# A change to a kernel

A Trainium2 kernel in Tile for eight cores. Each change is traced through the code before it is run; then its result is given, and at the end why.

## The inputs

From the reference program:

~~~python
kernel_name = 'mk_decoder_postln_d1_seqx_r4_5d1401'
~~~

The reference program's inputs, by name, type and shape, before any split over the cores:

~~~text
x: bfloat16 [32, 112, 256]
ctx_1024: bfloat16 [32, 375, 256]
L0_attn_Wq: bfloat16 [256, 256]
L0_attn_bq: bfloat16 [256]
L0_attn_Wk: bfloat16 [256, 256]
L0_attn_bk: bfloat16 [256]
L0_attn_Wv: bfloat16 [256, 256]
L0_attn_bv: bfloat16 [256]
L0_attn_Wo: bfloat16 [256, 256]
L0_attn_bo: bfloat16 [256]
L0_xattn_in_proj_weight: bfloat16 [768, 256]
L0_xattn_in_proj_bias: bfloat16 [768]
L0_xattn_out_proj_weight: bfloat16 [256, 256]
L0_xattn_out_proj_bias: bfloat16 [256]
L0_xattn_lambda_q1: bfloat16 [8]
L0_xattn_lambda_k1: bfloat16 [8]
L0_xattn_lambda_q2: bfloat16 [8]
L0_xattn_lambda_k2: bfloat16 [8]
L0_ffn_gate_w: bfloat16 [8, 256]
L0_ffn_w1: bfloat16 [8, 1024, 256]
L0_ffn_w2: bfloat16 [8, 256, 1024]
L0_ffn_w3: bfloat16 [8, 1024, 256]
~~~

## The kernel

This version passes the check below.

~~~python
import numpy as np
import concourse.bass as bass
import concourse.tile as tile
from concourse import mybir
from concourse.dve_ops import TENSOR_MUL_SAT
from concourse.libnrt import PhysicalAddress, get_dma_mask_from_physical, logical_to_physical_core_id
BF = mybir.dt.bfloat16
F32 = mybir.dt.float32
ALU = mybir.AluOpType
ACT = mybir.ActivationFunctionType
AX = mybir.AxisListType
NB, T, D, S = 4, 112, 256, 375
NT = NB * T
NS = NB * S
E, F = 8, 1024
EPS = 1e-5
N_ARMS = 128
def input_shard_spec():
    m = ("core_a", "core_b", "hbm")
    return {"x": (m, None, None), "ctx_1024": (m, None, None)}
def _const_table():
    t = np.zeros((128, 4 + 2 + 128 + 128), np.float32)
    r = np.arange(128)
    for j in range(4):
        t[:, j] = (r % 32) // 8 == j
    for j in range(2):
        t[:, 4 + j] = (r % 32) // 16 == j
    t[:, 6:134] = np.eye(128)
    t[:, 134:] = np.triu(np.ones((128, 128)), 1)
    return t
def kernel(tc, ins, outs):
    nc = tc.nc
    table = nc.inline_tensor(_const_table())
    with tc.sbuf_pool(name="top", bufs=1) as top:
        flag = top.tile([1, 1], mybir.dt.int32, name="flag")
        decoder(tc, ins, outs, table, flag)
        again = nc.values_load(flag[0:1, 0:1], min_val=0, max_val=1)
        with tc.If(again > 0):
            decoder(tc, ins, outs, table, None)
def decoder(tc, ins, outs, table, flag):
    nc = tc.nc
    safe = flag is None
    x, ctx = ins["x"], ins["ctx_1024"]
    out = outs[0]
    V, A, G, PE = nc.vector, nc.scalar, nc.gpsimd, nc.tensor
    with (
        tc.sbuf_pool(name="per", bufs=1) as sp,
        tc.sbuf_pool(name="wk", bufs=2) as wk,
    ):
        at_cm = tc.sbuf_pool(name="at", bufs=1)
        at = at_cm.__enter__()
        def load_t(dst, src):
            if not safe:
                nc.sync.dma_start_transpose(out=dst, in_=src)
                return
            rows, cols = src.shape
            with tc.psum_pool(name="ld", bufs=2) as lp:
                for lo in range(0, rows, 128):
                    m = min(128, rows - lo)
                    nat = wk.tile([128, 1024], BF, name="nat", bufs=1)
                    nc.sync.dma_start(out=nat[:m, 0:cols], in_=src[lo:lo + m, :])
                    for k in range(cols // 128):
                        pt = lp.tile([128, 128], BF, name="pt")
                        PE.transpose(pt[:, :m], nat[:m, k * 128:(k + 1) * 128], ident[:m, :m])
                        V.tensor_copy(dst[:, k, lo:lo + m], pt[:, :m])
        def tload(name, src, cols):
            t = at.tile([128, 2, cols], BF, name=name)
            load_t(t[:], src)
            return t
        ident = sp.tile([128, 128], BF, name="ident")
        if safe:
            nc.gpsimd.dma_start(out=ident[:], in_=table[:, 6:134])
        xflat = x[:, :, :].flatten_outer_dims()
        cflat = ctx[:, :, :].flatten_outer_dims()
        xT = tload("xT", xflat, NT)
        WqT = tload("WqT", ins["L0_attn_Wq"][:, :], 256)
        WkT = tload("WkT", ins["L0_attn_Wk"][:, :], 256)
        WvT = tload("WvT", ins["L0_attn_Wv"][:, :], 256)
        ipT = tload("ipT", ins["L0_xattn_in_proj_weight"][:, :], 768)
        ctxT = at.tile([128, 2, 1504], BF, name="ctxT")
        load_t(ctxT[:, :, 0:1488], cflat[0:1488, :])
        WoT = tload("WoT", ins["L0_attn_Wo"][:, :], 256)
        ctail = tload("ctail", cflat[1484:1500, :], 16)
        opT = tload("opT", ins["L0_xattn_out_proj_weight"][:, :], 256)
        def expert(pool, e):
            ts = [pool.tile([128, *sh], BF, name=f"{n}T{e}") for n, sh in (("w1", (2, F)), ("w3", (2, F)), ("w2", (8, D)))]
            for t, n in zip(ts, ("w1", "w3", "w2")):
                load_t(t[:], ins["L0_ffn_" + n][e, :, :])
            return ts
        wT = [expert(sp, e) for e in range(E - 1)]
        bcol = sp.tile([128, 4, 2], BF, name="bcol")
        ipb = ins["L0_xattn_in_proj_bias"]
        nc.scalar.dma_start(out=bcol[:, 0], in_=ins["L0_attn_bq"][:].rearrange("(g p) -> p g", p=128))
        nc.scalar.dma_start(out=bcol[:, 1], in_=ins["L0_attn_bk"][:].rearrange("(g p) -> p g", p=128))
        xn = at.tile([T, NB, D], BF, name="xn")
        nc.scalar.dma_start(out=xn[:], in_=x[:, :, :].rearrange("b t d -> t b d"))
        nc.scalar.dma_start(out=bcol[:, 2:4], in_=ipb[0:512].rearrange("(j g p) -> p j g", p=128, j=2))
        brow = sp.tile([128, 4, D], BF, name="brow")
        cmask = sp.tile([128, 6], F32, name="cmask")
        nc.gpsimd.dma_start(out=cmask[:], in_=table[:, 0:6])
        nc.gpsimd.dma_start(out=brow[:, 0], in_=ins["L0_attn_bv"][:].partition_broadcast(128))
        nc.gpsimd.dma_start(out=brow[:, 2], in_=ins["L0_attn_bo"][:].partition_broadcast(128))
        if not safe:
            nc.gpsimd.dma_start(out=ident[:], in_=table[:, 6:134])
        nc.gpsimd.dma_start(out=brow[:, 1], in_=ipb[512:768].partition_broadcast(128))
        nc.gpsimd.dma_start(out=brow[:, 3], in_=ins["L0_xattn_out_proj_bias"][:].partition_broadcast(128))
        def fill(ap, v, eng=G):
            eng.memset(ap, v)
        bcf = sp.tile([128, 4, 2], F32, name="bcf")
        V.tensor_copy(bcf[:, 0:2], bcol[:, 0:2])
        V.tensor_copy(bcf[:, 2:4], bcol[:, 2:4])
        bkm = sp.tile([128, 2], F32, name="bkm")
        V.tensor_scalar(out=bkm[:], in0=cmask[:, 4:6], scalar1=bcf[:, 1, 1:2], scalar2=None, op0=ALU.mult)
        Vs = at.tile([T, NB, 16, 17], BF, name="Vs")
        Vc = at.tile([128, NB * 3, 16, 17], BF, name="Vc")
        NE = 6
        ebuf = [at.tile([128, 2 * 448 + 16], BF, name=f"eb{i}") for i in range(NE + 4)]
        qT = at.tile([128, 2, NT + 16], BF, name="qT")
        Kbd = [at.tile([128, 2, NT], BF, name=f"Kbd{g}") for g in range(2)]
        KcT = at.tile([128, 2, 1504], BF, name="KcT")
        Qbd = at.tile([128, 2, 4, NT], BF, name="Qbd")
        xres = at.tile([T, NB, D], BF, name="xres")
        x1b = at.tile([T, NB, D], BF, name="x1b")
        x1r = at.tile([T, NB, D], BF, name="x1r")
        x1T = at.tile([128, 2, NT], BF, name="x1T")
        x2b = sp.tile([128, NB, D], BF, name="x2b")
        sid = sp.tile([128, NB, E], F32, name="sid")
        x2T = sp.tile([128, 2, NT], BF, name="x2T")
        gT = sp.tile([128, 2, E], BF, name="gT")
        rall = sp.tile([T, NB, 48], F32, name="rall")
        mhalf = sp.tile([T, 1], F32, name="mhalf")
        fill(mhalf[:], -0.5)
        one = sp.tile([T, 1], F32, name="one")
        fill(one[:], 1.0)
        eps = sp.tile([T, 1], F32, name="eps")
        fill(eps[:], EPS)
        fill(qT[:, :, NT:], 0.0)
        for i in range(NE + 4):
            fill(ebuf[i][:, 896:], 0.0)
        fill(Vs[:, :, :, 16:17], 1.0)
        fill(Vc[:, :, :, 16:17], 1.0)
        fill(KcT[:, :, 1500:], 0.0)
        fill(ctxT[:, :, 1500:], 0.0)
        fill(x2b[96:], 0.0)
        fill(sid[96:], 0.0)
        ones = sp.tile([T, 128], BF, name="ones")
        fill(ones[:], 1.0)
        iota = sp.tile([128, 2 * NT], mybir.dt.float16, name="iota")
        G.iota(iota[:], pattern=[[1, 2 * NT]], base=1, channel_multiplier=0, allow_small_or_imprecise_dtypes=True)
        for b in range(NB):
            G.tensor_tensor(out=xres[:, b], in0=xn[:, b], in1=brow[:T, 2], op=ALU.add)
        ectr = [0]
        def next_e():
            t = ebuf[ectr[0] % NE]
            ectr[0] += 1
            return t
        def ln_stats(r):
            st = wk.tile([T, 6], F32, name="st", bufs=4)
            mv = wk.tile([T, 2], F32, name="mv", bufs=4)
            rs = wk.tile([T, 1], F32, name="rs", bufs=4)
            V.bn_stats(out=st[:], in_=r)
            V.bn_aggr(out=mv[:], in_=st[:])
            V.tensor_scalar(out=mv[:, 1:2], in0=mv[:, 1:2], scalar1=EPS, scalar2=None, op0=ALU.add)
            G.tensor_tensor(out=rs[:], in0=mv[:, 1:2], in1=mhalf[:], op=ALU.pow)
            return mv, rs
        def ln(r, ob):
            ln_apply(r, ob, *ln_stats(r))
        def ln_apply(r, ob, mv, rs):
            V.tensor_scalar(out=ob, in0=r, scalar1=mv[:, 0:1], scalar2=rs[:, 0:1], op0=ALU.subtract, op1=ALU.mult)
        with tc.psum_pool(name="ps", bufs=1) as pp:
            edge = [0]
            def ms(shape, dt=F32):
                if edge[0]:
                    return wide(shape, dt)
                return pp.tile(shape, dt, name="x", bufs=2)
            def wide(shape, dt=F32):
                return pp.tile(shape, dt, name="sc", bufs=3)
            def sc():
                return pp.tile([128, 2, 512], F32, name="sc", bufs=3)
            def transpose_tokens(src, dst, al=None):
                pt = (al or ms)([128, 2, T], BF)
                for k in range(2):
                    PE.transpose(pt[:, k, :], src[:, k * 128:(k + 1) * 128], ident[:T, :T])
                V.tensor_copy(dst, pt[:])
            def warm(n):
                p = sc()
                for _ in range(n):
                    PE.matmul(p[:, 0, 0:448], wz[:, 0:128], wz[:], start=True, stop=True)
            wz = at.tile([128, 448], BF, name="wz")
            V.memset(wz[:], 0.0)
            warm(8)
            pq = sc()
            for g in range(2):
                for k in range(2):
                    PE.matmul(pq[:, g, 0:NT], WqT[:, k, g * 128:(g + 1) * 128], xT[:, k, :], start=k == 0, stop=k == 1)
            for g in range(2):
                A.activation(qT[:, g, 0:NT], pq[:, g, 0:NT], ACT.Identity, bias=bcf[:, 0, g:g + 1])
            pk = [ms([128, NT]) for _ in range(2)]
            for g in range(2):
                for k in range(2):
                    PE.matmul(pk[g][:], WkT[:, k, g * 128:(g + 1) * 128], xT[:, k, :], start=k == 0, stop=k == 1)
            V.scalar_tensor_tensor(
                out=Kbd[0][:], in0=pk[0][:].unsqueeze(1).broadcast_to([128, 2, NT]), scalar=bcf[:, 1, 0:1],
                in1=cmask[:, 4:6].unsqueeze(2).broadcast_to([128, 2, NT]), op0=ALU.add, op1=ALU.mult,
            )
            for i in range(2):
                A.activation(Kbd[1][:, i], pk[1][:], ACT.Identity, bias=bkm[:, i:i + 1], scale=cmask[:, 4 + i:5 + i])
            warm(6)
            def self_scores(b):
                es = []
                for g in range(2):
                    for h2 in range(2):
                        if (g * 2 + h2) % 2 == 0:
                            e = ebuf[(b * 2 if b < 2 else NE + (b - 2) * 2) + g]
                        p = sc()
                        for q in range(2):
                            rows = slice(64 * h2 + 32 * q, 64 * h2 + 32 * q + 32)
                            PE.matmul(p[:, q, 0:224], qT[rows, g, b * T:b * T + 128], Kbd[g][rows, :, b * T:(b + 1) * T], start=True, stop=True)
                        A.activation(e[:T, h2 * 448:(h2 + 1) * 448].rearrange("p (q n) -> p q n", q=2), p[:T, :, 0:224], ACT.Exp, scale=1.0 / 16)
                    es.append(e)
                return es
            def out_proj(o, w, res, al=None, held=False):
                al = al or ms
                oT = wk.tile([128, 2, T], BF, name="oT", bufs=4)
                transpose_tokens(o, oT[:], al)
                yield 1
                p = al([T, D])
                for k in range(2):
                    PE.matmul(p[:], oT[:, k, :], w[:, k, :], start=k == 0, stop=k == 1 and not held)
                if held:
                    PE.matmul(p[:], ident[:T, :T], res, start=False, stop=True)
                    return p
                r = wk.tile([T, D], F32, name="r", bufs=4)
                V.tensor_tensor(out=r[:], in0=p[:], in1=res, op=ALU.add)
                return r
            def self_av(b, es):
                o = at.tile([T, D], BF, name=f"os{b}")
                av = pp.tile([128, 16, 17], F32, name="x", bufs=2)
                first = True
                for g in range(2):
                    for blk in range(4):
                        for j in range(2):
                            h = g * 8 + blk * 2 + j
                            off = blk * 224 + j * 112
                            PE.matmul(av[:, h], es[g][:T, off:off + 128], Vs[:, b, h, :], start=first, stop=True, skip_group_check=True)
                            first = False
                V.reciprocal(rall[:, b, 32:48], av[:T, :, 16])
                V.tensor_tensor(
                    out=o[:].rearrange("p (h d) -> p h d", d=16), in0=av[:T, :, 0:16],
                    in1=rall[:, b, 32:48].unsqueeze(2).broadcast_to([T, 16, 16]), op=ALU.mult,
                )
                return o
            def self_out(b, o, al=None):
                r = yield from out_proj(o[:], WoT, xres[:, b], al)
                mv, rs = ln_stats(r[:])
                yield -3
                ln_apply(r[:], x1b[:, b], mv, rs)
                yield 1
                transpose_tokens(x1b[:, b], x1T[:, :, b * T:(b + 1) * T], al)
                G.tensor_tensor(out=x1r[:, b], in0=x1b[:, b], in1=brow[:T, 3], op=ALU.add)
                yield 1
                p = (al or ms)([128, 2, T])
                for g in range(2):
                    for k in range(2):
                        PE.matmul(p[:, g], ipT[:, k, g * 128:(g + 1) * 128], x1T[:, k, b * T:(b + 1) * T], start=k == 0, stop=k == 1)
                for g in range(2):
                    V.scalar_tensor_tensor(
                        out=Qbd[:, g, :, b * T:(b + 1) * T],
                        in0=p[:, g].unsqueeze(1).broadcast_to([128, 4, T]), scalar=bcf[:, 2, g:g + 1],
                        in1=cmask[:, 0:4].unsqueeze(2).broadcast_to([128, 4, T]), op0=ALU.add, op1=ALU.mult,
                    )
                yield 1
            def self_v(b2):
                p = sc()
                for i in range(2):
                    b = b2 * 2 + i
                    for k in range(2):
                        PE.matmul(p[:T, i, 0:D], xT[:, k, b * T:(b + 1) * T], WvT[:, k, :], start=k == 0, stop=k == 1)
                for i in range(2):
                    V.tensor_tensor(
                        out=Vs[:, b2 * 2 + i, :, 0:16], in0=p[:T, i, 0:D].rearrange("p (h d) -> p h d", d=16),
                        in1=brow[:T, 0].rearrange("p (h d) -> p h d", d=16), op=ALU.add,
                    )
            def ctx_keys(j):
                p = sc()
                for g in range(2):
                    for k in range(2):
                        PE.matmul(p[:, g, 0:500], ipT[:, k, 256 + g * 128:256 + (g + 1) * 128], ctxT[:, k, j * 500:(j + 1) * 500], start=k == 0, stop=k == 1)
                for g in range(2):
                    A.activation(KcT[:, g, j * 500:(j + 1) * 500], p[:, g, 0:500], ACT.Identity, bias=bcf[:, 3, g:g + 1])
            def ctx_values(u):
                p = sc()
                for i in range(2):
                    for k in range(2):
                        PE.matmul(p[:, i, 0:D], ctxT[:, k, (u + i) * 125:(u + i) * 125 + 128], ipT[:, k, 512:768], start=k == 0, stop=k == 1)
                V.tensor_tensor(
                    out=Vc[:, u:u + 2, :, 0:16], in0=p[:, :, 0:D].rearrange("p i (h d) -> p i h d", d=16),
                    in1=brow[:, 1].rearrange("p (h d) -> p h d", d=16).unsqueeze(1).broadcast_to([128, 2, 16, 16]), op=ALU.add,
                )
            def run(gen):
                for _ in gen:
                    pass
            def soft_rows(p, n, scale, blocks):
                m = wk.tile([T, 1], F32, name="rs", bufs=4)
                V.tensor_reduce(out=m[:], in_=p, axis=AX.X, op=ALU.max)
                V.tensor_scalar(out=m[:], in0=m[:], scalar1=-scale, scalar2=None, op0=ALU.mult)
                e = ebuf[0]
                A.activation(e[:T, 0:n], p, ACT.Exp, bias=m[:], scale=scale)
                c = n // blocks
                pt = wide([128, 3, 128], BF)
                for i in range(blocks):
                    PE.transpose(pt[:c, i, 0:T], e[:T, i * c:(i + 1) * c], ident[:T, :T])
                et = ebuf[1][:, 0:384].rearrange("p (i t) -> p i t", i=3)
                V.tensor_copy(et[:c, 0:blocks, 0:T], pt[:c, 0:blocks, 0:T])
                return et
            def safe_self(b):
                o = at.tile([T, D], BF, name=f"os{b}")
                for h in range(16):
                    g, blk, j = h // 8, h % 8 // 2, h % 2
                    rows = slice(32 * blk, 32 * blk + 32)
                    p = wide([T, T])
                    PE.matmul(p[:], Kbd[g][rows, j, b * T:(b + 1) * T], qT[rows, g, b * T:(b + 1) * T], start=True, stop=True)
                    et = soft_rows(p[:], T, 1.0 / 16, 1)
                    av = ms([T, 17])
                    PE.matmul(av[:], et[:T, 0, 0:T], Vs[:, b, h, :], start=True, stop=True)
                    r = rall[:, b, 32 + h:33 + h]
                    V.reciprocal(r, av[:, 16:17])
                    V.tensor_scalar(out=o[:, h * 16:(h + 1) * 16], in0=av[:, 0:16], scalar1=r, scalar2=None, op0=ALU.mult)
                return o
            def safe_cross(b):
                o = ob[b] = wk.tile([T, D], BF, name="o")
                for h in range(16):
                    g, blk = h // 8, h % 8 // 2
                    rows = slice(32 * blk, 32 * blk + 32)
                    part = wk.tile([T, 16], F32, name="part")
                    for i in range(2):
                        p = wide([T, S])
                        PE.matmul(p[:], Qbd[rows, g, h % 2 * 2 + i, b * T:(b + 1) * T], KcT[rows, g, b * S:(b + 1) * S], start=True, stop=True)
                        et = soft_rows(p[:], S, 8.0 ** -0.5, 3)
                        av = ms([T, 17])
                        for c in range(3):
                            PE.matmul(av[:], et[:125, c, 0:T], Vc[:125, b * 3 + c, h, :], start=c == 0, stop=c == 2)
                        r = rall[:, b, h * 2 + i:h * 2 + i + 1]
                        V.reciprocal(r, av[:, 16:17])
                        V.tensor_tensor(out=r, in0=r, in1=cf[:T, i:i + 1], op=ALU.mult)
                        if i == 0:
                            V.tensor_scalar(out=part[:], in0=av[:, 0:16], scalar1=r, scalar2=None, op0=ALU.mult)
                        else:
                            V.scalar_tensor_tensor(out=o[:, h * 16:(h + 1) * 16], in0=av[:, 0:16], scalar=r, in1=part[:], op0=ALU.mult, op1=ALU.add)
            if safe:
                V.tensor_copy(ctxT[:, :, 1488:1500], ctail[:, :, 4:16])
                for i in range(2):
                    self_v(i)
                for i in range(3):
                    ctx_keys(i)
                for i in range(0, 12, 2):
                    ctx_values(i)
                for b in range(NB):
                    run(self_out(b, safe_self(b)))
            else:
                es = [self_scores(0)]
                self_v(0)
                es += [self_scores(1)]
                os_ = [self_av(0, es[0])]
                run(self_out(0, os_[0]))
                es += [self_scores(2), self_scores(3)]
                os_ += [self_av(1, es[1])]
                ctx_keys(0)
                ctx_values(0)
                ctx_values(2)
                self_v(1)
                os_ += [self_av(b, es[b]) for b in (2, 3)]
                ctx_keys(1)
                V.tensor_copy(ctxT[:, :, 1488:1500], ctail[:, :, 4:16])
                ctx_keys(2)
                for u in range(4, 12, 2):
                    ctx_values(u)
            gn = sp.tile([E, D], BF, name="gn")
            nc.gpsimd.dma_start(out=gn[:], in_=ins["L0_ffn_gate_w"][:, :])
            lamv = sp.tile([128, 4, 8], BF, name="lamv")
            for i, n in enumerate(("q1", "k1", "q2", "k2")):
                nc.gpsimd.dma_start(out=lamv[:, i], in_=ins["L0_xattn_lambda_" + n][:].partition_broadcast(128))
            tri = sp.tile([128, 128], BF, name="tri")
            nc.gpsimd.dma_start(out=tri[:], in_=table[:, 134:])
            lp = sp.tile([128, 2, 8], F32, name="lp")
            ls = sp.tile([128, 2], F32, name="ls")
            cf = sp.tile([128, 2], F32, name="cf")
            lv = lamv[:].rearrange("p (a b) c -> p a b c", b=2)
            V.tensor_tensor(out=lp[:], in0=lv[:, :, 0], in1=lv[:, :, 1], op=ALU.mult)
            V.tensor_reduce(out=ls[:], in_=lp[:], axis=AX.X, op=ALU.add)
            A.activation(ls[:], ls[:], ACT.Exp)
            G.memset(cf[:, 0:1], 0.8)
            V.scalar_tensor_tensor(out=cf[:, 1:2], in0=ls[:, 1:2], scalar=-0.2, in1=ls[:, 0:1], op0=ALU.add, op1=ALU.subtract)
            V.tensor_scalar(out=cf[:, 1:2], in0=cf[:, 1:2], scalar1=0.8, scalar2=None, op0=ALU.mult)
            pg = ms([128, 2, E], BF)
            for k in range(2):
                PE.transpose(pg[:, k, :], gn[:, k * 128:(k + 1) * 128], ident[:E, :E])
            V.tensor_copy(gT[:], pg[:])
            M = sp.tile([T, NB, E], BF, name="M")
            R = route_tiles(sp)
            Pe = sp.tile([128, E, 2, NT], BF, name="P")
            Pl = {0: wk.tile([128, 2, NT], BF, name="Pl")}
            def P(e, b):
                return Pe[:, e, b] if b < 2 else Pl[e][:, b - 2]
            dummy = sp.tile([T, 1], F32, name="dummy")
            io8 = sp.tile([T, 2, E], mybir.dt.uint32, name="io8")
            G.iota(io8[:], pattern=[[0, 2], [1, E]], base=0, channel_multiplier=0)
            def scores(b, g, c, h2):
                p = sc()
                for q in range(2):
                    blk = h2 * 2 + q
                    rows = slice(32 * blk, 32 * blk + 32)
                    PE.matmul(p[:, q, 0:448], KcT[rows, g, b * S + c * 125:b * S + c * 125 + 128], Qbd[rows, g, :, b * T:(b + 1) * T], start=True, stop=True)
                return p
            def exps(p):
                e = next_e()
                A.activation(e[:125, 0:896].rearrange("p (q n) -> p q n", q=2), p[:125, :, 0:448], ACT.Exp, scale=8.0 ** -0.5)
                return e
            avs, ob = {}, {}
            def values(e, b, g, c, h2):
                if c == 0 and h2 == 0:
                    avs[b, g] = pp.tile([128, 16, 17], F32, name="x", bufs=2)
                av = avs[b, g]
                for q in range(2):
                    for j in range(4):
                        h = (h2 * 2 + q) * 2 + j // 2
                        off = q * 448 + j * 112
                        PE.matmul(av[:, h * 2 + j % 2], e[:125, off:off + 128], Vc[:125, b * 3 + c, g * 8 + h, :], start=c == 0 and h2 == 0 and q == 0 and j == 0, stop=c == 2, skip_group_check=True)
                if c == 2 and h2 == 1:
                    norm(b, g, av)
            def norm(b, g, av):
                if g == 0:
                    ob[b] = wk.tile([T, D], BF, name="o")
                rr = rall[:, b, g * 16:(g + 1) * 16]
                rc = wk.tile([T, 8, 2], F32, name="rc")
                t = wk.tile([T, 16, 17], F32, name="t")
                V.tensor_copy(t[:], av[:T])
                V.reciprocal(rr, t[:, :, 16])
                V.tensor_tensor(out=rc[:], in0=rr.rearrange("p (h s) -> p h s", s=2), in1=cf[:T].unsqueeze(1).broadcast_to([T, 8, 2]), op=ALU.mult)
                t0 = t[:, :, 0:16]
                V.tensor_tensor(out=t0, in0=t0, in1=rc[:].rearrange("p h s -> p (h s)").unsqueeze(2).broadcast_to([T, 16, 16]), op=ALU.mult)
                t2 = t0.rearrange("p (h s) d -> p h s d", s=2)
                V.tensor_tensor(out=ob[b][:, g * 128:(g + 1) * 128].rearrange("p (h d) -> p h d", d=16), in0=t2[:, :, 1], in1=t2[:, :, 0], op=ALU.add)
            def cross_out(b, al=None):
                al = al or ms
                last = b == NB - 1
                yield 0 if last else 3
                r = yield from out_proj(ob[b][:], opT, x1r[:, b], al, last)
                mv, rs = ln_stats(r[:])
                yield -3
                ln_apply(r[:], x2b[:T, b], mv, rs)
                yield 1
                transpose_tokens(x2b[:T, b], x2T[:, :, b * T:(b + 1) * T], al)
                yield 1
                gs = al([T, E])
                for k in range(2):
                    PE.matmul(gs[:], x2T[:, k, b * T:(b + 1) * T], gT[:, k, :], start=k == 0, stop=k == 1)
                route_top(nc, R, b, gs, io8, M[:, b])
                yield 2
                rk = al([T, E])
                PE.matmul(rk[:], tri[:T, :T], M[:, b], start=True, stop=b == 0)
                for bb in range(b):
                    PE.matmul(rk[:], ones[:, :T], M[:, bb], start=False, stop=bb == b - 1)
                if last:
                    counts(al)
                V.scalar_tensor_tensor(out=sid[:T, b], in0=rk[:], scalar=1.0, in1=M[:, b], op0=ALU.add, op1=ALU.mult)
                yield 0
                if last:
                    V.tensor_scalar(out=cnt[:], in0=cp[0][:], scalar1=1.0, scalar2=float(NT), op0=ALU.max, op1=ALU.min)
                    for bb in (2, 3):
                        select(V, 0, bb)
                    V.tensor_copy(pf[0][:, 1:], cp[0][:])
                V.tensor_scalar(out=R["rk"][:, b], in0=rk[:], scalar1=1.0, scalar2=None, op0=ALU.add)
                if b < 2:
                    for e in range(E):
                        if e % 2 == 0:
                            yield -1
                        select(V, e, b)
            def select(eng, e, b):
                eng.tensor_scalar(out=P(e, b), in0=iota[:, 0:NT], scalar1=sid[:, b, e:e + 1], scalar2=None, op0=ALU.is_equal)
            cnt = sp.tile([128, E], mybir.dt.int32, name="cnt")
            pf = [sp.tile([128, E + 1], F32, name=f"pf{i}") for i in range(4)]
            for t in pf:
                G.memset(t[:, 0:1], 0.0)
            cp = []
            def counts(al):
                cp.append(al([128, E]))
                for b in range(NB):
                    PE.matmul(cp[0][:], ones[:], M[:, b], start=b == 0, stop=b == NB - 1)
            if safe:
                for b in range(NB):
                    safe_cross(b)
                    run(cross_out(b))
            else:
                units = [(b, g, c, h2) for b in range(NB) for g in range(2) for c in range(3) for h2 in range(2)]
                n = len(units)
                chains = []
                eng = mybir.EngineType
                with tc.manual_schedule(engines={eng.PE, eng.Activation, eng.DVE, eng.Pool}):
                    es_, done = [], 0
                    now = [0]
                    def tick():
                        now[0] += 1
                        busy = False
                        for ch in list(chains):
                            if ch[1] <= now[0] and (ch[2] or not busy):
                                busy = busy or not ch[2]
                                lag = next(ch[0], None)
                                if lag is None:
                                    chains.remove(ch)
                                else:
                                    ch[1:] = [now[0] + abs(lag), lag < 0]
                    def start(gen):
                        chains.append([gen, now[0], False])
                    def av_upto(last):
                        nonlocal done
                        while done <= last and done < n:
                            u = units[done]
                            values(es_[done], *u)
                            done += 1
                            if done % 12 == 0 and done < n:
                                start(cross_out(u[0]))
                    start(self_out(1, os_[1]))
                    start(self_out(2, os_[2]))
                    start(self_out(3, os_[3]))
                    for p in range(0, n, 2):
                        ps = [scores(*units[p]), scores(*units[p + 1])]
                        tick()
                        edge[0] = 0
                        es_ += [exps(q) for q in ps]
                        av_upto(p - 2)
                        edge[0] = done > 0 and done % 6 == 0
                        tick()
                    edge[0] = 0
                    A.activation(dummy[:], mhalf[:], ACT.Silu)
                    av_upto(n)
                    last = cross_out(NB - 1, wide)
                    while True:
                        more = next(last, None) is not None
                        for ch in list(chains):
                            if next(ch[0], None) is None:
                                chains.remove(ch)
                        if not more and not chains:
                            break
        at_cm.__exit__(None, None, None)
        late_cm = tc.sbuf_pool(name="late", bufs=1)
        late = late_cm.__enter__()
        mine = [late.tile([T, D], BF, name=f"mine{b}") for b in range(NB)]
        fsend = late.tile([16, 2], BF, name="fsend")
        fever = late.tile([16, 8, 2], BF, name="fever")
        wT.append(expert(late, E - 1))
        with tc.psum_pool(name="ps2", bufs=1) as pp:
            def sh(eng, i, dims):
                r = eng.shape_register(i)
                eng.move_shape([r], [dims])
                return r
            pr, ar, vr = {}, {}, {}
            def regs(e):
                for eng, d in ((V, vr), (PE, pr), (A, ar)):
                    d[e] = sh(eng, e, [(1, eng.value_load(cnt[0:1, e:e + 1]))])
            yc = late.tile([128, 2, 3 * NT], BF, name="yc")
            yt = [late.tile([128, 2, 512], BF, name=f"yt{i}") for i in range(2)]
            PwT = late.tile([128, 7, NT + 16], BF, name="PwT")
            every = [late.tile([T, 8, D], BF, name=f"every{b}") for b in range(NB)]
            Pw = late.tile([T, NB, 2, 2 * NT], BF, name="Pw")
            ysm = late.tile([128, 7, D], BF, name="ysm")
            off = sp.tile([128, E + 1], mybir.dt.int32, name="off")
            slot = sp.tile([T, NB, 2], F32, name="slot")
            cs = sp.tile([T, NB, E], F32, name="cs")
            z8 = sp.tile([T, NB, 2, E], F32, name="z8")
            xs = {}
            def dispatch(e, k):
                if k == 0:
                    xs[e] = late.tile([128, 2, 512], BF, name="xs", bufs=2)
                xg = pp.tile([128, 512], F32, name="xg", bufs=1)
                for b in range(NB):
                    PE.matmul(xg[:, 0:NT].shape_from_register(pr[e]), x2b[:, b, k * 128:(k + 1) * 128], P(e, b).shape_from_register(pr[e]), start=b == 0, stop=b == NB - 1)
                if k == 0 or e > 0:
                    A.activation(xs[e][:, k, 0:NT].shape_from_register(ar[e]), xg[:, 0:NT].shape_from_register(ar[e]), ACT.Copy)
                else:
                    V.tensor_copy(xs[e][:, k, 0:NT].shape_from_register(vr[e]), xg[:, 0:NT].shape_from_register(vr[e]))
            def prefix():
                for i, d in enumerate((1, 2, 4)):
                    G.tensor_copy(pf[i + 1][:, 0:d], pf[i][:, 0:d])
                    G.tensor_tensor(out=pf[i + 1][:, d:], in0=pf[i][:, d:], in1=pf[i][:, :E + 1 - d], op=ALU.add)
                G.tensor_scalar(out=off[:], in0=pf[3][:], scalar1=2.0 * NT, scalar2=None, op0=ALU.min)
                G.tensor_tensor(out=cs[:], in0=R["rk"][:], in1=pf[3][:T, 0:E].unsqueeze(1).broadcast_to([T, NB, E]), op=ALU.add)
                G.tensor_tensor(out=z8[:], in0=R["oh"][:], in1=cs[:].unsqueeze(2).broadcast_to([T, NB, 2, E]), op=ALU.mult)
            def weights(b, i):
                V.tensor_scalar(out=Pw[:, b, i], in0=iota[:T, :], scalar1=slot[:, b, i:i + 1], scalar2=R["rz"][:, b, i:i + 1], op0=ALU.is_equal, op1=ALU.mult)
                if i == 1:
                    G.tensor_tensor(out=Pw[:, b, 0], in0=Pw[:, b, 0], in1=Pw[:, b, 1], op=ALU.add)
            def weights_t(w):
                pt = pp.tile([128, NT], BF, name="xg", bufs=1)
                for b in range(NB):
                    PE.transpose(pt[:, b * T:(b + 1) * T], Pw[:, b, 0, w * 128:(w + 1) * 128], ident[:T, :T])
                A.activation(PwT[:, w, 0:NT], pt[:], ACT.Copy)
            def second(e, f, h, y):
                for d in range(2):
                    PE.matmul(y[d][:].shape_from_register(pr[e]), wT[e][2][:, f, d * 128:(d + 1) * 128], h[:].shape_from_register(pr[e]), start=f == 0, stop=f == 7)
                if f == 7:
                    t = yt[e % 2]
                    A.activation(t[:, 0, 0:NT].shape_from_register(ar[e]), y[0][:].shape_from_register(ar[e]), ACT.Copy)
                    if e == E - 1:
                        V.tensor_copy(t[:, 1, 0:NT].shape_from_register(vr[e]), y[1][:].shape_from_register(vr[e]))
                    else:
                        A.activation(t[:, 1, 0:NT].shape_from_register(ar[e]), y[1][:].shape_from_register(ar[e]), ACT.Copy)
                    o = G.value_load(off[0:1, e:e + 1], min_val=0, max_val=2 * NT)
                    G.tensor_copy(yc[:, :, bass.ds(o, NT)], t[:, :, 0:NT])
            windows = {(4, 6): 0, (5, 0): 1, (5, 6): 2, (6, 0): 3, (6, 6): 4, (7, 0): 5, (7, 3): 6}
            eng = mybir.EngineType
            with tc.manual_schedule(engines={eng.PE, eng.Activation, eng.DVE, eng.Pool}):
                regs(0)
                dispatch(0, 0)
                dispatch(0, 1)
                prefix()
                for t in yt:
                    G.memset(t[:], 0.0)
                G.memset(PwT[:, :, NT:], 0.0)
                rw = route_weights(nc, R)
                regs(1)
                pend, step, hold = [], 0, 0
                bad = wk.tile([T, 1], BF, name="bad")
                def own_flag():
                    lo, hi = (wk.tile([T, 1], F32, name=n) for n in ("lo", "hi"))
                    flat = rall[:].rearrange("p b h -> p (b h)")
                    V.memset(fsend[:], 0.0)
                    V.tensor_reduce(out=hi[:], in_=flat, axis=AX.X, op=ALU.max)
                    V.tensor_reduce(out=lo[:], in_=flat, axis=AX.X, op=ALU.min)
                    V.tensor_scalar(out=hi[:], in0=hi[:], scalar1=1.0e25, scalar2=None, op0=ALU.is_lt)
                    V.tensor_scalar(out=lo[:], in0=lo[:], scalar1=1.0e-25, scalar2=hi[:], op0=ALU.is_gt, op1=ALU.mult)
                    V.tensor_scalar(out=bad[:], in0=lo[:], scalar1=-1.0, scalar2=1.0, op0=ALU.mult, op1=ALU.add)
                def send_flag():
                    p = pp.tile([16, 1], F32, name="xg", bufs=1)
                    PE.matmul(p[:], ones[0:T, 0:16], bad[:], start=True, stop=True)
                    V.tensor_scalar(out=fsend[:, 0:1], in0=p[:], scalar1=1.0, scalar2=None, op0=ALU.min)
                for e in range(E):
                    y = [pp.tile([128, NT], F32, name=f"y{d}", bufs=1) for d in range(2)]
                    for f in range(8):
                        step += 1
                        fs = slice(f * 128, (f + 1) * 128)
                        h1 = pp.tile([128, NT], F32, name="h1", bufs=2)
                        h3 = pp.tile([128, NT], F32, name="h3", bufs=3)
                        for hh, w in ((h1, wT[e][0]), (h3, wT[e][1])):
                            for k in range(2):
                                PE.matmul(hh[:].shape_from_register(pr[e]), w[:, k, fs], xs[e][:, k, 0:NT].shape_from_register(pr[e]), start=k == 0, stop=k == 1)
                        s = late.tile([128, NT], BF, name="s", bufs=3)
                        A.activation(s[:].shape_from_register(ar[e]), h1[:].shape_from_register(ar[e]), ACT.Silu)
                        h = late.tile([128, NT], BF, name="h", bufs=7)
                        V.custom_op(TENSOR_MUL_SAT, out=h[:].shape_from_register(vr[e]), in0=s[:].shape_from_register(vr[e]), in1=h3[:].shape_from_register(vr[e]), s0=3.3e38, s1=-3.3e38)
                        pend.append((e, f, h, y))
                        for _ in range(2):
                            if len(pend) > 3 and (pend[0][1] > 0 or step >= hold):
                                if pend[0][1] == 7:
                                    hold = step + 2
                                second(*pend.pop(0))
                        if e + 1 < E:
                            if f == 0:
                                Pl[e + 1] = wk.tile([128, 2, NT], BF, name="Pl")
                                for b in (2, 3):
                                    V.tensor_scalar(out=P(e + 1, b).shape_from_register(vr[e + 1]), in0=iota[:, 0:NT].shape_from_register(vr[e + 1]), scalar1=sid[:, b, e + 1:e + 2], scalar2=None, op0=ALU.is_equal)
                            if f in (2, 4):
                                dispatch(e + 1, f // 2 - 1)
                        if e == 0:
                            next(rw, None)
                        if f == 5 and e + 2 < E:
                            regs(e + 2)
                        if (e, f) == (0, 5):
                            V.tensor_reduce(out=slot[:], in_=z8[:], axis=AX.X, op=ALU.add)
                        if f == 6 and e < NB:
                            weights(e, 0)
                        if f == 1 and 0 < e <= NB:
                            weights(e - 1, 1)
                        if (e, f) == (5, 3):
                            own_flag()
                        if (e, f) == (7, 5):
                            send_flag()
                        if (e, f) in windows:
                            weights_t(windows[e, f])
                for q in pend:
                    second(*q)
                for i in range(5):
                    warm = pp.tile([128, NT], F32, name="xg", bufs=1)
                    PE.matmul(warm[:], ident[:], PwT[:, i, 0:NT], start=True, stop=True)
                for w in range(7):
                    pt = pp.tile([128, D], BF, name=("h1", "h3")[w % 2], bufs=2 + w % 2)
                    for d in range(2):
                        PE.transpose(pt[:, d * 128:(d + 1) * 128], yc[:, d, w * 128:(w + 1) * 128], ident[:])
                    (V.tensor_copy if w % 2 else A.copy)(ysm[:, w], pt[:])
                A.activation(dummy[:], mhalf[:], ACT.Sqrt, bias=one[:])
                ps = {}
                for b in range(NB):
                    p = ps[b] = pp.tile([128, D], F32, name=("h1", "h3")[b % 2], bufs=2 + b % 2)
                    for w in range(7):
                        PE.matmul(p[:], PwT[:, w, b * T:b * T + 128], ysm[:, w], start=w == 0, stop=False)
                    PE.matmul(p[:T], ident[:T, :T], x2b[:T, b], start=False, stop=True)
                st = [wk.tile([T, 6], F32, name=f"fs{b}") for b in range(NB)]
                mv = [wk.tile([T, 2], F32, name=f"fm{b}") for b in range(NB)]
                sd = [wk.tile([T, 1], F32, name=f"fd{b}") for b in range(NB)]
                def stats(b):
                    V.bn_stats(out=st[b][:], in_=ps[b][:T])
                    V.bn_aggr(out=mv[b][:], in_=st[b][:])
                    A.activation(sd[b][:], mv[b][:, 1:2], ACT.Sqrt, bias=eps[:])
                def final(b):
                    V.reciprocal(sd[b][:], sd[b][:])
                    ln_apply(ps[b][:T], mine[b][:, 0:D], mv[b], sd[b])
                stats(0)
                for b in range(NB):
                    if b + 1 < NB:
                        stats(b + 1)
                    final(b)
            rows = out[:, :, :].rearrange("(r b) t d -> b t r d", r=8)
            if safe:
                with tc.collective(replica_groups=[list(range(8))], shared_outs=[t[:] for t in every], sems=NB) as cc:
                    for b in range(NB):
                        cc.remote_dma_broadcast_einops(every[b][:], mine[b][:], remote_sem=cc.sems[b], repeat="R p f -> S p R f")
                    for b in range(NB):
                        cc.wait_inc(cc.sems[b], 16, acquire=[every[b][:]])
                        (nc.sync if b % 2 == 0 else nc.scalar).dma_start(out=rows[b], in_=every[b][:])
            else:
                with tc.collective(replica_groups=[list(range(8))], shared_outs=[fever[:], *(t[:] for t in every)], sems=NB + 1) as cc:
                    cc.remote_dma_broadcast_einops(fever[:], fsend[:], remote_sem=cc.sems[NB], repeat="R p f -> S p R f")
                    cc.wait_inc(cc.sems[NB], 16, acquire=[fever[:]])
                    for arm in tc.SwitchCoreId([eng.Pool, eng.SP, eng.Activation], n=N_ARMS):
                        chip = arm.logical - arm.logical % 8
                        phys = [logical_to_physical_core_id(chip + r, arm.node_id_4) for r in range(8)]
                        masks = [get_dma_mask_from_physical(q, phys[0]) for q in phys]
                        to = PhysicalAddress.from_phys(phys[0])
                        me = arm.logical % 8
                        for b in range(NB):
                            cc.remote_dma(every[b][:, me], mine[b][:], remote_sem=cc.sems[b], pid=to.pnc, routing_id=to.rid, dma_engine_mask=masks[me])
                        if me == 0:
                            for b in range(NB):
                                cc.wait_inc(cc.sems[b], sum(m.bit_count() for m in masks), acquire=[every[b][:]])
                                (nc.sync if b % 2 == 0 else nc.scalar).dma_start(out=rows[b], in_=every[b][:])
                p = pp.tile([1, 8], F32, name="xg", bufs=1)
                PE.matmul(p[:], ones[0:16, 0:1], fever[:, :, 0], start=True, stop=True)
                bad = wk.tile([1, 1], F32, name="bads")
                V.tensor_reduce(out=bad[:], in_=p[:], axis=AX.X, op=ALU.add)
                V.tensor_scalar(out=flag[:], in0=bad[:], scalar1=1.0, scalar2=None, op0=ALU.min)
        late_cm.__exit__(None, None, None)
def route_tiles(sp):
    t = lambda n, *sh: sp.tile([T, NB, *sh], F32, name=f"r{n}")
    r = dict(s=t("s", E), ng=t("ng", E), m=t("m", 8), oh=t("oh", 2, E), fac=t("fac", 2, E), d=t("d", 2, E),
             keep=t("keep", 2, E), ex=t("ex", 2, E), z=t("z", 2), rz=t("rz", 2), rk=t("rk", E))
    r["ix"] = sp.tile([T, NB, 8], mybir.dt.uint32, name="rix")
    return r
def route_top(nc, r, b, gs, io8, M):
    V = nc.vector
    oh = r["oh"][:, b]
    V.max(out=r["m"][:, b], in_=gs[:])
    V.max_index(out=r["ix"][:, b], in_max=r["m"][:, b], in_values=gs[:])
    V.tensor_tensor(out=oh, in0=io8[:], in1=r["ix"][:, b, 0:2].unsqueeze(2).broadcast_to([T, 2, E]), op=ALU.is_equal)
    V.tensor_tensor(out=M, in0=oh[:, 0], in1=oh[:, 1], op=ALU.add)
    V.tensor_copy(r["s"][:, b], gs[:])
def route_weights(nc, r):
    V, A = nc.vector, nc.scalar
    s, d, fac, keep, ex, oh = r["s"], r["d"], r["fac"], r["keep"], r["ex"], r["oh"]
    mb = r["m"][:, :, 0:2].unsqueeze(3).broadcast_to([T, NB, 2, E])
    V.scalar_tensor_tensor(out=r["ng"][:], in0=s[:], scalar=-1.0, in1=s[:], op0=ALU.mult, op1=ALU.max)
    V.tensor_tensor(out=d[:], in0=mb, in1=s[:].unsqueeze(2).broadcast_to([T, NB, 2, E]), op=ALU.subtract)
    V.tensor_tensor(out=fac[:], in0=mb, in1=r["ng"][:].unsqueeze(2).broadcast_to([T, NB, 2, E]), op=ALU.max)
    yield
    V.scalar_tensor_tensor(out=keep[:], in0=fac[:], scalar=0.02, in1=d[:], op0=ALU.mult, op1=ALU.is_ge)
    V.tensor_scalar(out=d[:], in0=d[:], scalar1=0.0, scalar2=None, op0=ALU.max)
    V.tensor_tensor(out=keep[:, :, 1], in0=keep[:, :, 1], in1=oh[:, :, 0], op=ALU.subtract)
    yield
    A.activation(ex[:], d[:], ACT.Tanh, scale=0.5)
    yield
    V.tensor_scalar(out=d[:], in0=ex[:], scalar1=1.0, scalar2=None, op0=ALU.add)
    V.tensor_scalar(out=ex[:], in0=ex[:], scalar1=-1.0, scalar2=1.0, op0=ALU.mult, op1=ALU.add)
    V.reciprocal(d[:], d[:])
    V.tensor_tensor(out=ex[:], in0=ex[:], in1=keep[:], op=ALU.mult)
    yield
    V.tensor_tensor(out=ex[:], in0=ex[:], in1=d[:], op=ALU.mult)
    V.tensor_reduce(out=r["z"][:], in_=ex[:], axis=AX.X, op=ALU.add)
    yield
    V.reciprocal(r["rz"][:], r["z"][:])
~~~

## The check

Each version is built for the chip and then run in the instruction-level simulator with its race detector on. The run must end, and the outputs must be finite and agree with the reference within bounds. A version can fail by a data race, a semaphore race, a deadlock, NaN or inf, wrong values, a read of memory that it has not written, or a refusal by the build. The simulator fills memory that was never written with NaN and refuses most reads of bytes that still belong to an earlier tile. Tile gives a tile its slot at its first write; tiles of one tag take their slots in the order in which the code first writes them, while other ready work may be reordered; a deadlock over slots is found when the kernel is built.

## Change 1, to the kernel above

~~~diff
--- before.py
+++ after.py
@@ -554,11 +554,12 @@
                 r = eng.shape_register(i)
                 eng.move_shape([r], [dims])
                 return r
-            pr, ar, vr = {}, {}, {}
+            pr, ar, vr, last = {}, {}, {}, []
             def regs(e):
                 for eng, d in ((V, vr), (PE, pr), (A, ar)):
                     d[e] = sh(eng, e, [(1, eng.value_load(cnt[0:1, e:e + 1]))])
             yc = late.tile([128, 2, 3 * NT], BF, name="yc")
+            zeros = late.tile([128, 128], BF, name="zeros")
             yt = [late.tile([128, 2, 512], BF, name=f"yt{i}") for i in range(2)]
             PwT = late.tile([128, 7, NT + 16], BF, name="PwT")
             every = [late.tile([T, 8, D], BF, name=f"every{b}") for b in range(NB)]
@@ -596,15 +597,19 @@
                     PE.transpose(pt[:, b * T:(b + 1) * T], Pw[:, b, 0, w * 128:(w + 1) * 128], ident[:T, :T])
                 A.activation(PwT[:, w, 0:NT], pt[:], ACT.Copy)
             def second(e, f, h, y):
+                clear = e == E - 1 and f == 0
                 for d in range(2):
-                    PE.matmul(y[d][:].shape_from_register(pr[e]), wT[e][2][:, f, d * 128:(d + 1) * 128], h[:].shape_from_register(pr[e]), start=f == 0, stop=f == 7)
+                    if clear:
+                        PE.matmul(y[d][:], zeros[:], PwT[:, 0, 0:NT], start=True, stop=False)
+                    PE.matmul(y[d][:].shape_from_register(pr[e]), wT[e][2][:, f, d * 128:(d + 1) * 128], h[:].shape_from_register(pr[e]), start=f == 0 and not clear, stop=f == 7)
                 if f == 7:
+                    if e == E - 1:
+                        A.activation(yc[:, 0, bass.ds(last[0], NT)], y[0][:], ACT.Copy)
+                        V.tensor_copy(yc[:, 1, bass.ds(last[1], NT)], y[1][:])
+                        return
                     t = yt[e % 2]
-                    A.activation(t[:, 0, 0:NT].shape_from_register(ar[e]), y[0][:].shape_from_register(ar[e]), ACT.Copy)
-                    if e == E - 1:
-                        V.tensor_copy(t[:, 1, 0:NT].shape_from_register(vr[e]), y[1][:].shape_from_register(vr[e]))
-                    else:
-                        A.activation(t[:, 1, 0:NT].shape_from_register(ar[e]), y[1][:].shape_from_register(ar[e]), ACT.Copy)
+                    for d in range(2):
+                        A.activation(t[:, d, 0:NT].shape_from_register(ar[e]), y[d][:].shape_from_register(ar[e]), ACT.Copy)
                     o = G.value_load(off[0:1, e:e + 1], min_val=0, max_val=2 * NT)
                     G.tensor_copy(yc[:, :, bass.ds(o, NT)], t[:, :, 0:NT])
             windows = {(4, 6): 0, (5, 0): 1, (5, 6): 2, (6, 0): 3, (6, 6): 4, (7, 0): 5, (7, 3): 6}
@@ -617,6 +622,7 @@
                 for t in yt:
                     G.memset(t[:], 0.0)
                 G.memset(PwT[:, :, NT:], 0.0)
+                G.memset(zeros[:], 0.0)
                 rw = route_weights(nc, R)
                 regs(1)
                 pend, step, hold = [], 0, 0
@@ -663,6 +669,8 @@
                                 dispatch(e + 1, f // 2 - 1)
                         if e == 0:
                             next(rw, None)
+                        if (e, f) == (7, 4):
+                            last += [q.value_load(off[0:1, e:e + 1], min_val=0, max_val=2 * NT) for q in (A, V)]
                         if f == 5 and e + 2 < E:
                             regs(e + 2)
                         if (e, f) == (0, 5):
@@ -687,10 +695,9 @@
                     for d in range(2):
                         PE.transpose(pt[:, d * 128:(d + 1) * 128], yc[:, d, w * 128:(w + 1) * 128], ident[:])
                     (V.tensor_copy if w % 2 else A.copy)(ysm[:, w], pt[:])
-                A.activation(dummy[:], mhalf[:], ACT.Sqrt, bias=one[:])
                 ps = {}
                 for b in range(NB):
-                    p = ps[b] = pp.tile([128, D], F32, name=("h1", "h3")[b % 2], bufs=2 + b % 2)
+                    p = ps[b] = pp.tile([128, D], F32, name=("y0", "y1", "h1", "h3")[b], bufs=(1, 1, 2, 3)[b])
                     for w in range(7):
                         PE.matmul(p[:], PwT[:, w, b * T:b * T + 128], ysm[:, w], start=w == 0, stop=False)
                     PE.matmul(p[:T], ident[:T, :T], x2b[:T, b], start=False, stop=True)
@@ -700,14 +707,12 @@
                 def stats(b):
                     V.bn_stats(out=st[b][:], in_=ps[b][:T])
                     V.bn_aggr(out=mv[b][:], in_=st[b][:])
-                    A.activation(sd[b][:], mv[b][:, 1:2], ACT.Sqrt, bias=eps[:])
                 def final(b):
-                    V.reciprocal(sd[b][:], sd[b][:])
+                    G.tensor_tensor(out=mv[b][:, 1:2], in0=mv[b][:, 1:2], in1=eps[:], op=ALU.add)
+                    G.tensor_tensor(out=sd[b][:], in0=mv[b][:, 1:2], in1=mhalf[:], op=ALU.pow)
                     ln_apply(ps[b][:T], mine[b][:, 0:D], mv[b], sd[b])
-                stats(0)
                 for b in range(NB):
-                    if b + 1 < NB:
-                        stats(b + 1)
+                    stats(b)
                     final(b)
             rows = out[:, :, :].rearrange("(r b) t d -> b t r d", r=8)
             if safe:
~~~

### Trace

1. The hunks in order.
- Hunk 1: `pr, ar, vr, last = {}, {}, {}, []` binds a list. A new `zeros` tile of [128, 128] BF joins `late` (256 bytes a partition).
- Hunk 2, in `second`: for e = 7, f = 0 a full 448-column matmul by `zeros` opens each of y0 and y1, and the register-shaped matmul then has start False. At e = 7, f = 7, ACT and DVE copy PSUM straight into `yc` at a register offset. For e < 7 both halves go through ACT.
- Hunk 3: `G.memset(zeros[:], 0.0)`.
- Hunk 4: at (7, 4), ACT and DVE each load `off[0:1, 7:8]`.
- Hunk 5: the dummy Sqrt goes; the four final `ps` tiles take tags y0, y1, h1 and h3.
- Hunk 6: Sqrt and reciprocal give way to a GpSimd add and a GpSimd pow; `stats(b)` and `final(b)` now run one after the other.

2. Name `last`. Could an older binding be met? `decoder` earlier binds `last = cross_out(NB - 1, wide)`, but hunk 1 rebinds it before `second` is ever called. `cross_out` has its own local `last`, and `av_upto(last)` has a parameter. `last += [...]` stands in `decoder` itself, so it extends the list that `second` closes over. Closed.

3. Is `last` filled before use? The loop pops only while `len(pend) > 3`, so (7, 7), appended last, cannot be at the head inside the loop. It is handled by `for q in pend: second(*q)`, after (7, 4). The list is built over `(A, V)`, so last[0] is an ACT value used by `A.activation` and last[1] a DVE value used by `V.tensor_copy`. Each register is used on its own engine. `off` is written by `G.tensor_scalar(out=off[:]...)` in `prefix()`, long before; Tile orders the loads after it.

4. Space. The growth is 256 bytes, but the total is close, so it is summed with 32-byte padding per tile.
- `per`: seven experts 86,016, Pe 14,336, the rest about 13,216, giving 113,568.
- `late`: mine 2,048, flags 64, expert 12,288, yc 5,376, yt 4,096, PwT 6,496, every 16,384, Pw 14,336, ysm 3,584, xs 4,096, s 2,688, h 6,272, zeros 256, giving 77,984.
- `wk`: Pl 3,584, r 4,096, t 2,176, oT 1,792, o 1,024, others about 1,536, giving 14,208; the safe copy adds nat 2,048 and part 128, giving 16,384.

The safe total is 207,936, plus 32 for `flag`, or 207,968. The Trainium skill's SBUF page gives about 208 KiB usable, 212,992 bytes. About 5,000 bytes remain, so it fits.

5. The opening matmul. `zeros` is stationary [128, 128], and `PwT[:, 0, 0:NT]` is moving [128, 448]; both are bf16 in SBUF, and 448 is at most 512. Who writes PwT window 0? `weights_t(0)` at (4, 6): four transposes, each giving 128 rows by 112 columns, fill `pt` entirely, and ACT copies all 448 columns. It precedes e = 7 in program order, and Tile makes PE wait for ACT. `zeros` is set by GpSimd before the expert loop. A non-finite PwT would make 0 × value NaN. The entries are 0 or `rz`, and that same PwT already multiplies `ysm` into the output, so no new class of input turns NaN.

6. The accumulation bits. y0 and y1 are separate tiles, each padded to one bank. For d = 0: clear with start True, 448 columns written with zero and their bits set; then f = 0 with start False adds over cnt columns, and f = 1 to 7 add likewise. The Trainium skill's PSUM page says that a matmul without `first_mm` adds where the bit is set. For d = 1 the clear hits the other bank, so d = 0's partial sum survives. Columns from cnt to 447 hold 0.

7. Does the stop flag matter, since f = 7's stopping matmul covers only cnt columns while all 448 are read? The page states that `last_mm` has no observable effect, so the values are complete. In the passing code a narrower closing matmul already appears: `p[:T]` closes a group opened on `p[:]`, without `skip_group_check`. That case reads only the rows that the closing matmul covers, however, so it does not settle the simulator's group bookkeeping. A small residue remains here.

8. Reads of y. ACT reads y[0] while DVE reads y[1]: different banks, so no collision. PE's next use of y0 and y1 is the final `ps`, after the transposes that depend on these very copies.

9. Writes to `yc`. off[7] is at most 896, and 896 + 448 = 1344 = 3·NT, in bounds. With 896 assignments in all, off[7] + cnt7 = 896, so the transposes' columns 0 to 895 are all written. Example: cnt7 = 100 gives offset 796; columns 796 to 895 are data and 896 to 1243 zero, and the latter are never read.
 Does expert 6's `G.tensor_copy` race the new writes? It covers off[6] to off[6] + 447, overlapping from off[7] on. Formerly both copies ran on GpSimd; now the pair crosses engines. Both accesses name `yc` with offsets bounded 0 to 896, so their possible ranges intersect, and Tile's write-after-write tracking makes ACT and DVE wait for GpSimd. ACT's row 0 and DVE's row 1 are disjoint from each other. Closed by the access history.

10. The slots of `ps`. Banks: xg 1, y0 1, y1 1, h1 2, h3 3, total 8, with the bufs tuple (1, 1, 2, 3) agreeing with the earlier tags. ps[0] takes y0 after expert 7's ACT read and ps[1] takes y1 after its DVE read; both precede the transposes in the dependency chain, so no cycle. ps[2] takes h1 after w = 4 (the two h1 slots rotate through w = 0, 2, 4, 6), and ps[3] takes h3; their evacuations by ACT or DVE depend on no `ps`. No deadlock. Each `ps` starts with start True and its 112 rows are read only after the residual matmul.

11. The final norm. `bn_aggr` writes mv on DVE; GpSimd adds `eps` [112, 1] and raises to `mhalf`, all SBUF fp32, so no PSUM operand reaches GpSimd. `ln_stats` already uses this pow form with −0.5. The add and the pow work on the same partitions, so the same Q7 core serves both; Tile also tracks that dependency. `ln_apply` on DVE waits for `sd`. For b = 0 to 3 DVE waits on GpSimd each time, and GpSimd waits only for that b's `bn_aggr`: slower, no cycle. (var + eps)^−0.5 equals the former 1/sqrt(var + eps). Removing the Sqrt warm-up leaves `one` unused and removes no wait that another line needs.

12. Experts 0 to 6. `for d in range(2)` copies y[d] through ACT, as the old else branch did for e < 7; `yt` is zeroed before. Expert 7 returns before the GpSimd load, so `yt` and that load drop out together.

13. Weighing. No fault was met. The riskiest new access is the cross-engine overwrite of `yc` behind GpSimd's expert-6 copy. It is closed by Tile tracking the overlap of two bounded ranges in one tile. Second is the full-width read of y, closed for its data by the zero matmul with start True; the group whose stopping matmul is narrower and the narrow SBUF margin leave some doubt. The forecast is that the version passes.

Verdict before the run: it passes the check (chance of passing: 82 in 100).

### Result

The version passed the check.

## Why change 1 passed

A near version read memory that it had not written, or went out of bounds:

~~~text
concourse.bass_interp.WorkerFailure: Worker process crashed during simulation: 1 (exit code 1), 2 (exit code 1), 3 (exit code 1), 4 (exit code 1), 5 (exit code 1), 6 (exit code 1), 7 (exit code 1), 8 (exit code 1)
Worker 1 raised RuntimeError: Attempt to read data for psum tensor y0_2592 (id: 278) accessed memory that's potentially conflicting with
- sc_1311 (line 179, id: 116)
- y0_2454 (line 639, id: 256)
~~~

From that version to this one:

~~~diff
--- before.py
+++ after.py
@@ -560,4 +560,5 @@
                     d[e] = sh(eng, e, [(1, eng.value_load(cnt[0:1, e:e + 1]))])
             yc = late.tile([128, 2, 3 * NT], BF, name="yc")
+            zeros = late.tile([128, 128], BF, name="zeros")
             yt = [late.tile([128, 2, 512], BF, name=f"yt{i}") for i in range(2)]
             PwT = late.tile([128, 7, NT + 16], BF, name="PwT")
@@ -597,6 +598,9 @@
                 A.activation(PwT[:, w, 0:NT], pt[:], ACT.Copy)
             def second(e, f, h, y):
+                clear = e == E - 1 and f == 0
                 for d in range(2):
-                    PE.matmul(y[d][:].shape_from_register(pr[e]), wT[e][2][:, f, d * 128:(d + 1) * 128], h[:].shape_from_register(pr[e]), start=f == 0, stop=f == 7)
+                    if clear:
+                        PE.matmul(y[d][:], zeros[:], PwT[:, 0, 0:NT], start=True, stop=False)
+                    PE.matmul(y[d][:].shape_from_register(pr[e]), wT[e][2][:, f, d * 128:(d + 1) * 128], h[:].shape_from_register(pr[e]), start=f == 0 and not clear, stop=f == 7)
                 if f == 7:
                     if e == E - 1:
@@ -619,4 +623,5 @@
                     G.memset(t[:], 0.0)
                 G.memset(PwT[:, :, NT:], 0.0)
+                G.memset(zeros[:], 0.0)
                 rw = route_weights(nc, R)
                 regs(1)
@@ -704,5 +709,6 @@
                     V.bn_aggr(out=mv[b][:], in_=st[b][:])
                 def final(b):
-                    V.tensor_scalar(out=sd[b][:], in0=mv[b][:, 1:2], scalar1=EPS, scalar2=-0.5, op0=ALU.add, op1=ALU.pow)
+                    G.tensor_tensor(out=mv[b][:, 1:2], in0=mv[b][:, 1:2], in1=eps[:], op=ALU.add)
+                    G.tensor_tensor(out=sd[b][:], in0=mv[b][:, 1:2], in1=mhalf[:], op=ALU.pow)
                     ln_apply(ps[b][:T], mine[b][:, 0:D], mv[b], sd[b])
                 for b in range(NB):
~~~

The easiest place to break is the last expert's full-width read: `A.activation(yc[:, 0, bass.ds(last[0], NT)], y[0][:], ACT.Copy)` and its DVE twin read 448 columns, while the register-shaped matmuls write only expert 7's count.

The line that keeps it right is `PE.matmul(y[d][:], zeros[:], PwT[:, 0, 0:NT], start=True, stop=False)`. It gives the new tile all 448 columns as zeros. `start=f == 0 and not clear` then lets the narrow matmuls add on top. The Trainium skill's PSUM page states both halves: `first_mm` clears the bank's bits and overwrites, and a later matmul adds where the bit is set. y0 and y1 lie in separate banks, so the second clear leaves the first sum alone.

The near version lacked `zeros`, its memset and that matmul. Its read of `y0_2592` met bytes still belonging to `y0_2454` and `sc_1311`. That tile is expert 7's y0, since every other read of a tile named y0 covers only columns that its own matmuls wrote: experts 0 to 6 read by the same count, and `ps[0]` is written in full. The message and the check's rule on an earlier tile's bytes decide that case. The `final` lines also differ, but the message does not concern them.

The surplus zeros in `yc` are harmless: the offset is at most 896, 896 + 448 = 1344 = 3·NT, and the transposes read only columns 0 to 895.

The trace in hindsight. The forecast was right. Steps 5 and 6 decided it: finite operands, then a full-width clear with the narrow sums added.

Step 9 has one false equality, "off[7] + cnt7 = 896". `cnt` is clamped to at least 1 while `off` comes from the unclamped counts, so an empty expert 7 gives 896 + 1 = 897. Its verdict stands, since column 896 is not read. Step 4's safe total of 207,968 bytes adds up as written but is too high: the safe copy never calls `norm` and never reaches the lines that set `flag`, so it does not write `t`, `rc` and `bads`, 2,368 bytes in all. The verdict that the space fits stands. The other numbers recount.

The pass settles in the simulator the doubt of step 7, the full-width read of a group whose stopping matmul is narrower, and the build settles the space margin of step 4. Step 9's ordering behind expert 6's copy rested on Tile's access tracking, and the race detector reported nothing there. A chip run was not run.

To carry over. When a register-shaped PSUM read is widened to the full tile, check that every column of that tile has been written first, as here by a full-width matmul with start True and stop False, after which the narrower matmuls no longer start the group.
